# A change to a kernel

A Trainium2 kernel in raw Bass. Each change is traced through the code before it is run; then its result is given, and at the end why.

## The inputs

From the reference program:

~~~python
kernel_name = 'mk_conv_seq_d1_conv_nhwc128_r2_e515cf'
_drawn_inputs = setup_inputs
def setup_inputs(seed: int=0):
    np.random.seed(seed)
    _w = jnp.asarray
    def _rec_inputs():
        import jax
        import jax.numpy as jnp
        _gk = jax.random.key(seed)
        x = -0.0002928 + 1 * jax.random.normal(jax.random.fold_in(_gk, 1), (8, 32, 32, 64), jnp.float32)
        return x
    x = _rec_inputs()
    def _L0_conv_setup():
        import jax, jax.numpy as jnp
        import numpy as np
        GROUPS = 8
        EPS = 1e-05
        def group_norm(x, gamma, beta):
            B, H, W, C = x.shape
            g = GROUPS
            xg = x.reshape(B, H, W, g, C // g)
            mean = jnp.mean(xg, axis=(1, 2, 4), keepdims=True)
            var = jnp.var(xg, axis=(1, 2, 4), keepdims=True)
            xg = (xg - mean) / jnp.sqrt(var + EPS)
            return gamma * xg.reshape(B, H, W, C) + beta
        key = jax.random.key(seed)
        ks = jax.random.split(key, 6)
        B, H, W, C = (8, 32, 32, 64)
        s = 1.0 / np.sqrt(C)
        return {'x': jax.random.normal(ks[0], (B, H, W, C), jnp.float32), 'gamma': jnp.ones((C,), jnp.float32), 'beta': jnp.zeros((C,), jnp.float32), 'wq': jax.random.normal(ks[1], (C, C), jnp.float32) * s, 'bq': jnp.zeros((C,), jnp.float32), 'wk': jax.random.normal(ks[2], (C, C), jnp.float32) * s, 'bk': jnp.zeros((C,), jnp.float32), 'wv': jax.random.normal(ks[3], (C, C), jnp.float32) * s, 'bv': jnp.zeros((C,), jnp.float32), 'wp': jax.random.normal(ks[4], (C, C), jnp.float32) * s, 'bp': jnp.zeros((C,), jnp.float32)}
    _L0_conv_all = _L0_conv_setup()
    _L0_conv_in = {k: v for k, v in _L0_conv_all.items() if k in ('gamma', 'beta', 'wq', 'bq', 'wk', 'bk', 'wv', 'bv', 'wp', 'bp')}
    del _L0_conv_all
    return {'x': x, 'L0_conv_gamma': _L0_conv_in['gamma'], 'L0_conv_beta': _L0_conv_in['beta'], 'L0_conv_wq': _L0_conv_in['wq'], 'L0_conv_bq': _L0_conv_in['bq'], 'L0_conv_wk': _L0_conv_in['wk'], 'L0_conv_bk': _L0_conv_in['bk'], 'L0_conv_wv': _L0_conv_in['wv'], 'L0_conv_bv': _L0_conv_in['bv'], 'L0_conv_wp': _L0_conv_in['wp'], 'L0_conv_bp': _L0_conv_in['bp']}
def setup_inputs(seed=0):
    import zlib
    import numpy as np
    out = dict(_drawn_inputs(seed))
    spreads = {'L0_conv_gamma': (1.0, 0.2),
     'L0_conv_beta': (0.0, 0.1),
     'L0_conv_bq': (0.0, 0.562),
     'L0_conv_bk': (0.0, 0.8),
     'L0_conv_bv': (0.0, 0.1),
     'L0_conv_bp': (0.0, 0.1)}
    factors = {}
    for name, (base, spread) in spreads.items():
        noise = np.random.default_rng([zlib.crc32(name.encode()), seed]).standard_normal(out[name].shape)
        drawn = base * np.exp(spread * noise) if base else spread * noise
        out[name] = jnp.asarray(drawn.astype(out[name].dtype))
    for name, factor in factors.items():
        out[name] = (out[name] * factor).astype(out[name].dtype)
    return out
~~~

## The kernel

This version passes the check below. Parts that the changes do not touch are left out, as marked.

~~~python
import numpy as np
import concourse.bass as bass
from concourse import mybir
from contextlib import ExitStack
def attention_block(nc, x, bp, beta, packed_in, x_turned, out):
    fp32 = mybir.dt.float32
    fp32r = mybir.dt.float32r
    ALU = mybir.AluOpType
    ACT = mybir.ActivationFunctionType
    AX = mybir.AxisListType
    BATCH, HEIGHT, WIDTH, C = x.shape
    PIXELS = HEIGHT * WIDTH
    P = 128
    T = PIXELS // P
    HALF = PIXELS // 2
    PAIRS = T // 2
    DEN_TILES = 4
    ROWS = P // DEN_TILES
    SCALE = float(C) ** -0.5
    EPS = 1e-5
    RING = 3
    SUMS = T - 1
    DMA = 16
    COLUMNS = 5
    CONSTS = 2 * P + COLUMNS
    x_nat = x.rearrange("b h w c -> b (h w) c").rearrange("b (p t) c -> b p (t c)", p=P)
    out_nat = out.rearrange("b h w c -> b (h w) c").rearrange("b (p t) c -> b p (t c)", p=P)
    def in_all_partitions(v):
        return v.rearrange("(o c) -> o c", o=1).to_broadcast([P, C])
    ctx = ExitStack()
    with ctx:
        def sb(name, shape, dt=fp32):
            return ctx.enter_context(nc.sbuf_tensor(name, shape, dt))
        def ps(name, shape):
            return ctx.enter_context(nc.psum_tensor(name, shape, fp32))
        def sem(name):
            return ctx.enter_context(nc.semaphore(name))
        packed = sb("packed", [P, packed_in.shape[1]])
        identity = packed[:, 0:P]
# ... lines 40 to 42 left out
        wk2 = packed[:, CONSTS + P:CONSTS + 2 * P]
        w_v_turned = packed[0:C, CONSTS + 2 * P:CONSTS + 2 * P + C]
        w_p = packed[0:C, CONSTS + 2 * P + C:CONSTS + 3 * P]
        minus_identity = sb("minus_identity", [P, P])
        w_vp = sb("w_vp", [P, P])
        w_vp_s = [sb(f"w_vp_s{u}", [P, P]) for u in range(2)]
        ones = sb("ones", [P, P])
        minus_ones = sb("minus_ones", [P, P])
        guard = sb("guard", [P, P], fp32r)
# ... lines 52 to 59 left out
        x_T = [sb(f"x_T{z}", [P, HALF]) for z in range(BATCH)]
# ... lines 61 to 63 left out
        minus_mean = sb("minus_mean", [P, BATCH])
# ... lines 65 to 67 left out
        gain_col = sb("gain_col", [P, BATCH])
        chunk_max = sb("chunk_max", [P, BATCH, T])
# ... lines 70 to 72 left out
        xn = [sb(f"xn{u}", [P, HALF]) for u in range(2)]
# ... lines 74 to 89 left out
        scores = [ps(f"scores{u}", [P, PIXELS]) for u in range(2)]
        wide = ps("wide", [P, PIXELS])
        attn = ps("attn", [P, HALF])
        misc = ps("misc", [P, HALF])
        consts_loaded = sem("consts_loaded")
# ... lines 95 to 103 left out
        guard_done = sem("guard_done")
        half_done = sem("half_done")
        zeros_done = sem("zeros_done")
        rows_cleared = sem("rows_cleared")
        minus_identity_done = sem("minus_identity_done")
        biases_made = sem("biases_made")
        bias_qk_done = sem("bias_qk_done")
        w_vp_done = sem("w_vp_done")
# ... lines 112 to 115 left out
        sum_T_done = sem("sum_T_done")
        mean_made = sem("mean_made")
        first_mean_done = sem("first_mean_done")
        mean_done = sem("mean_done")
        squares_done = sem("squares_done")
        var_made = sem("var_made")
        var_eps_done = sem("var_eps_done")
# ... lines 123 to 128 left out
        xn_done = sem("xn_done")
        first_mean_row_made = sem("first_mean_row_made")
        rows_made = sem("rows_made")
        centred_done = sem("centred_done")
        scaled_done = sem("scaled_done")
        residual_done = sem("residual_done")
# ... lines 135 to 143 left out
        keys_done = sem("keys_done")
# ... lines 145 to 150 left out
        max_done = sem("max_done")
        maxT_made = sem("maxT_made")
        maxT_copied = sem("maxT_copied")
        scores_made = sem("scores_made")
# ... lines 155 to 169 left out
        def pixels(ap):
            return ap.rearrange("p (t c) -> p t c", t=T)
        def per_channel(ap):
            return ap.unsqueeze(1).to_broadcast([P, T, C])
        def exists(b):
            return b < BATCH
        def flip_of(b, i):
            return (i + 1) % 2 if b == 0 else i % 2
        def last_outcome(tt):
            return scores[tt // 2][:, tt % 2 * HALF:tt % 2 * HALF + P]
        MEAN_ROW = slice(2 * P, 2 * P + C)
        GAIN_ROW = slice(2 * P + C, 3 * P)
        FIRST_GAIN_ROW = slice(3 * P, 3 * P + C)
        BIAS_ROW = slice(3 * P + C, 4 * P)
        LAST = BATCH - 1
# ... lines 185 to 187 left out
            def load_turned(z):
                sp.dma_start(x_T[z][:, :], x_turned[z]).then_inc(xT_loaded[z], DMA)
            def load_x(z):
                sp.dma_start(values[z][:, :], x_nat[z]).then_inc(x_loaded[z], DMA)
            def place_max(p):
                sp.wait_ge(maxT_copied, p)
                if p <= 2:
                    sp.wait_ge(rows_cleared, 2)
                else:
                    sp.wait_ge(scores_made, T * (p - 1))
                for row in (0, C):
                    sp.dma_start(max_rows[p % 2][row:row + 1, :].bitcast(fp32).rearrange("o (t q) -> o t q", t=T),
                                 max_T[p % 2][:, :].bitcast(fp32)).then_inc(max_placed[p % 2], DMA)
            def store(b):
                sp.wait_ge(y_done, b + 1)
                sp.dma_start(out_nat[b], y_out[b % 2][:, :]).then_inc(y_stored[b % 2], DMA)
# ... lines 204 to 229 left out
        def _(pool):
            def rstd_of(z):
                pool.wait_ge(var_eps_done, z + 1)
                nc.gpsimd.tensor_tensor(rstd[:, z:z + 1], var_eps[:, z:z + 1], minus_half[:, :],
                                        ALU.pow).then_inc(rstd_done, 1)
            def first_steps(s):
                pool.wait_ge(keys_done, s + 1)
                nc.gpsimd.tensor_tensor(step[s][:, :], keys[s][:, P:HALF], keys[s][:, 0:HALF - P],
                                        ALU.subtract).then_inc(first_step_done, 1)
            def split_first(s):
                if s == 0:
                    pool.wait_ge(k_first_hi_done, 1)
                    pool.wait_ge(keys_done, 1)
                else:
                    pool.wait_ge(k_hi_done, s)
                if s >= RING:
                    pool.wait_ge(scores_made, T * (s - RING + 1))
                nc.gpsimd.tensor_tensor(first_lo[s % RING][:, :], keys[s % 2][:, 0:P],
                                        k_hi[s % RING][:, 0:P].bitcast(fp32), ALU.subtract).then_inc(first_lo_done, 1)
            def split_step(s):
                pool.wait_ge(step_hi_done, s + 1)
                nc.gpsimd.tensor_tensor(step_lo[s % RING][:, :], step[s % 2][:, :],
                                        step_hi[s % RING][:, :].bitcast(fp32), ALU.subtract).then_inc(step_lo_done, 1)
            def sum_probs(b, i):
                if i == 1:
                    pool.wait_ge(exp_done, T * b + 2)
                    if b >= 2:
                        pool.wait_ge(den_made, b - 1)
                    so_far = probs[0]
                else:
                    pool.wait_ge(exp_done, T * b + i + 1)
                    pool.wait_ge(sum_done, SUMS * b + i - 1)
                    so_far = prob_sum[b % 2]
                nc.gpsimd.tensor_tensor(prob_sum[b % 2][:, :], so_far[:, :], probs[i][:, :],
                                        ALU.add).then_inc(sum_done, 1)
# ... lines 265 to 268 left out
            rstd_of(0)
            pool.wait_ge(rows_loaded, 2 * DMA)
            nc.gpsimd.tensor_tensor(beta_bp[:, :], beta_all[:, :], bp_all[:, :], ALU.add).then_inc(beta_bp_done, 1)
            rstd_of(1)
            first_steps(0)
            split_first(0)
            for x_half in range(2):
                half = slice(x_half * HALF, (x_half + 1) * HALF)
                pool.wait_ge(q_first_done, x_half + 1)
                nc.gpsimd.tensor_tensor(q_lo[0][:, half], q_first[:, half], q_hi[0][:, half].bitcast(fp32),
                                        ALU.subtract).then_inc(q_first_lo_done, 1)
            split_step(0)
            first_steps(1)
            split_first(1)
            split_step(1)
            for b in range(LAST):
                s, z = b + 2, b + 3
                for i in range(1, T):
                    sum_probs(b, i)
                    if b == 0 and i == 1:
                        rstd_of(2)
                if exists(z):
                    rstd_of(z)
                if exists(s):
# ... lines 293 to 295 left out
        def _(act):
            def sum_turned(z):
                act.wait_ge(xT_loaded[z], DMA)
                if z > 1:
                    act.wait_ge(sum_T_done, z - 1)
                nc.scalar.activation(unused[0][:, :], x_T[z][:, :], ACT.Copy,
                                     accum_out=sum_T[:, z:z + 1]).then_inc(sum_T_done, 1)
            def copy_mean(z):
                act.wait_ge(mean_made, z + 1)
                if z == 3:
                    act.wait_ge(var_eps_done, z)
                if z > 3:
                    act.wait_ge(den_made, z - 3)
                nc.scalar.copy(minus_mean[:, z:z + 1], misc[:, 2 * P:2 * P + 1]).then_inc(mean_done, 1)
            def sum_squares(z):
                if z < 2:
                    act.wait_ge(first_mean_done, z + 1)
                else:
                    act.wait_ge(mean_done, z - 1)
                if z > 0:
                    act.wait_ge(squares_done, z)
                nc.scalar.activation(unused[1][:, :], x_T[z][:, :], ACT.Square, bias=minus_mean[:, z:z + 1],
                                     accum_out=square_sum[:, z:z + 1]).then_inc(squares_done, 1)
            def gain_of(s):
                act.wait_ge(rstd_done, s + 1)
                nc.scalar.activation(gain_col[:, s:s + 1], rstd[:, s:s + 1], ACT.Identity,
                                     scale=gamma_col).then_inc(gain_done, 1)
            def round_q(s, x_half, made_in):
                half = slice(x_half * HALF, (x_half + 1) * HALF)
                if x_half == 0:
                    act.wait_ge(q_made, s + 1)
                nc.scalar.activation(q_hi[s % RING][:, half], made_in, ACT.Identity,
                                     bias=bias_q[:, 0:1]).then_inc(q_hi_done, 1)
            def copy_keys(s, made_in):
                act.wait_ge(k_made, s + 1)
                if s == 0:
                    act.wait_ge(k_first_hi_done, 1)
                if s >= 2:
                    act.wait_ge(first_lo_done, s - 1)
                nc.scalar.activation(keys[s % 2][:, :], made_in, ACT.Identity,
                                     bias=bias_k[:, 0:1]).then_inc(keys_done, 1)
            def round_k(s):
                act.wait_ge(keys_done, s + 1)
                nc.scalar.copy(k_hi[s % RING][:, :], keys[s % 2][:, :]).then_inc(k_hi_done, 1)
            def round_step(s):
                if s < 2:
                    act.wait_ge(first_step_done, s + 1)
                else:
                    act.wait_ge(step_done, s - 1)
                nc.scalar.copy(step_hi[s % RING][:, :], step[s % 2][:, :]).then_inc(step_hi_done, 1)
            def exp_tile(b, i):
                act.wait_ge(scores_made, T * b + i + 1)
                if b > 0:
                    act.wait_ge(pv_done, T * (b - 1) + i + 1)
                    act.wait_ge(sum_done, SUMS * (b - 1) + max(i, 1))
                nc.scalar.activation(probs[i][:, :], scores[flip_of(b, i)][:, :], ACT.Exp,
                                     scale=SCALE).then_inc(exp_done, 1)
            def copy_attn(b):
                act.wait_ge(pv_done, T * b + T)
                if b >= 2:
                    act.wait_ge(y_made, b - 1)
                nc.scalar.copy(attn_T[b % 2][:, :], attn[:, :]).then_inc(attn_copied, 1)
            def copy_den(b, made_in):
                act.wait_ge(den_made, b + 1)
                if b >= 2:
                    act.wait_ge(den_turned, b - 1)
                nc.scalar.copy(den_rows[b % 2][:, :], made_in[:, 0:PIXELS // DEN_TILES]).then_inc(den_copied, 1)
            def scale_w_vp(b):
                if b >= 2:
                    act.wait_ge(y_made, b - 1)
                if b == 0:
                    act.wait_ge(first_gain_done, 1)
                else:
                    act.wait_ge(gain_done, b)
                nc.scalar.activation(w_vp_s[b % 2][:, :], w_vp[:, :], ACT.Identity,
                                     scale=gain_col[:, b:b + 1]).then_inc(w_vp_s_done, 1)
            act.wait_ge(ones_done, 1)
            nc.scalar.activation(table_use[:, :], ones[:, 0:1], ACT.Exp)
            act.wait_ge(consts_loaded, DMA)
            nc.scalar.activation(minus_identity[:, :], identity, ACT.Identity, scale=-1.0).then_inc(minus_identity_done, 1)
            sum_squares(0)
            sum_turned(1)
            act.wait_ge(biases_made, 1)
            act.wait_ge(zeros_done, 1)
            for rows in (slice(0, C), slice(C, P)):
                nc.scalar.copy(w_vp[rows, rows], wide[rows, 0:C]).then_inc(w_vp_done, 1)
            sum_squares(1)
            act.wait_ge(q_made, 1)
# ... lines 384 to 391 left out
            for x_half in range(2):
                half = slice(x_half * HALF, (x_half + 1) * HALF)
                act.wait_ge(q_hi_done, x_half + 1)
                nc.scalar.activation(q_first[:, half], scores[1][:, half], ACT.Identity,
                                     bias=bias_q[:, 0:1]).then_inc(q_first_done, 1)
            act.wait_ge(first_mean_done, 2)
            nc.scalar.activation(centred_T[:, :], x_T[1][:, :], ACT.Identity,
                                 bias=minus_mean[:, 1:2]).then_inc(centred_T_done, 1)
            act.wait_ge(centred_T_done, 1)
            act.wait_ge(gain_done, 1)
            nc.scalar.activation(xn[1][:, :], centred_T[:, :], ACT.Identity,
                                 scale=gain_col[:, 1:2]).then_inc(second_xn_done, 1)
            round_step(0)
            sum_turned(2)
            copy_keys(1, attn[:, :])
            round_k(1)
            copy_mean(2)
            round_q(1, 0, attn[:, :])
            round_q(1, 1, misc[:, :])
            round_step(1)
            for b in range(BATCH):
                s, z = b + 2, b + 3
                if b > 0:
                    copy_attn(b - 1)
                exp_tile(b, 0)
                if b == 0:
                    sum_squares(2)
                exp_tile(b, 1)
                if exists(z):
                    sum_turned(z)
                exp_tile(b, 2)
                if b > 0 and exists(s):
                    gain_of(s)
                exp_tile(b, 3)
                if exists(z):
                    copy_mean(z)
                if b == LAST:
                    scale_w_vp(b - 1)
                if b > 0:
                    copy_den(b - 1, misc)
                exp_tile(b, 4)
                if b == 0:
                    gain_of(s)
                if exists(z):
                    sum_squares(z)
                exp_tile(b, 5)
                if 0 < b < LAST:
                    scale_w_vp(b - 1)
# ... lines 440 to 461 left out
        def _(dve):
            def add_eps(z, minus_variance):
                dve.wait_ge(var_made, z + 1)
                if z >= 3:
                    dve.wait_ge(maxT_made, z - 2)
                nc.vector.tensor_scalar(var_eps[:, z:z + 1], minus_variance, -1.0, EPS, ALU.mult,
                                        ALU.add).then_inc(var_eps_done, 1)
            def normalise(s):
                dve.wait_ge(gain_done, s)
                dve.wait_ge(mean_done, s - 1)
                dve.wait_ge(q_made, s - 1)
                dve.wait_ge(k_made, s - 1)
                nc.vector.tensor_scalar(xn[s % 2][:, :], x_T[s][:, :], minus_mean[:, s:s + 1], gain_col[:, s:s + 1],
                                        ALU.add, ALU.mult).then_inc(xn_done, 1)
            def centre(s):
                dve.wait_ge(x_loaded[s], DMA)
                if s == 0:
                    dve.wait_ge(first_mean_row_made, 1)
                else:
                    dve.wait_ge(rows_made, s)
                    if s >= 2:
                        dve.wait_ge(den_turned, s - 1)
                nc.vector.tensor_tensor(pixels(values[s][:, :]), pixels(values[s][:, :]), per_channel(misc[:, MEAN_ROW]),
                                        ALU.add).then_inc(centred_done, 1)
            def scale(s):
                dve.wait_ge(rows_made, max(s, 1))
                dve.wait_ge(centred_done, s + 1)
                gain_row = misc[:, FIRST_GAIN_ROW if s == 0 else GAIN_ROW]
                nc.vector.tensor_tensor(pixels(residual[s][:, :]), pixels(values[s][:, :]), per_channel(gain_row),
                                        ALU.mult).then_inc(scaled_done, 1)
            def add_bias(s):
                dve.wait_ge(scaled_done, s + 1)
                nc.vector.tensor_tensor(pixels(residual[s][:, :]), pixels(residual[s][:, :]),
                                        per_channel(misc[:, BIAS_ROW]), ALU.add).then_inc(residual_done, 1)
            def split_q(s, x_half, made_in):
                half = slice(x_half * HALF, (x_half + 1) * HALF)
                dve.wait_ge(q_hi_done, 2 * s + x_half + 1)
                nc.vector.scalar_tensor_tensor(q_lo[s % RING][:, half], made_in, bias_q[:, 0:1],
                                               q_hi[s % RING][:, half].bitcast(fp32), ALU.add,
                                               ALU.subtract).then_inc(q_lo_done, 1)
            def key_steps(s):
                dve.wait_ge(keys_done, s + 1)
                dve.wait_ge(step_lo_done, s - 1)
                nc.vector.scalar_tensor_tensor(step[s % 2][:, :], scores[0][:, P:HALF], bias_k[:, 0:1],
                                               keys[s % 2][:, 0:HALF - P], ALU.add,
                                               ALU.subtract).then_inc(step_done, 1)
            def reduce_chunk(p, j, made_in):
                if not exists(p):
                    return
                dve.wait_ge(chunk_made, T * p + j + 1)
                nc.vector.reduce_max(chunk_max[:, p, j:j + 1], made_in[:, :], AX.X).then_inc(max_done, 1)
            def copy_maxT(p):
                dve.wait_ge(maxT_made, p)
                if p >= 3:
                    dve.wait_ge(max_placed[p % 2], 2 * DMA * ((p - 1) // 2))
                nc.vector.tensor_copy(max_T[p % 2][:, :], misc[0:T, 0:P]).then_inc(maxT_copied, 1)
            def invert(b, made_in):
                dve.wait_ge(den_turned, b + 1)
                turned = made_in[:, 0:2 * P:ROWS].rearrange("p (k a c) -> p k a c", k=2, a=2)
                nc.vector.reciprocal(inv_den[:, b, :].rearrange("p (c k a) -> p k a c", c=2, k=2),
                                     turned).then_inc(inv_done, 1)
            def divide(b):
                dve.wait_ge(y_made, b + 1)
                dve.wait_ge(inv_done, b + 1)
                nc.vector.tensor_tensor(pixels(misc[:, :]), pixels(misc[:, :]),
                                        inv_den[:, b, :].unsqueeze(2).to_broadcast([P, T, C]),
                                        ALU.mult).then_inc(y_mul_done, 1)
            def finish(b):
                dve.wait_ge(y_mul_done, b + 1)
                dve.wait_ge(residual_done, b + 1)
                if b >= 2:
                    dve.wait_ge(y_stored[b % 2], DMA * (b // 2))
                nc.vector.tensor_tensor(y_out[b % 2][:, :], misc[:, :], residual[b][:, :],
                                        ALU.add).then_inc(y_done, 1)
            def sum_last(b, i):
                if i == 1:
                    dve.wait_ge(exp_done, T * b + 2)
                    dve.wait_ge(den_made, b - 1)
                    so_far = probs[0]
                else:
                    dve.wait_ge(exp_done, T * b + i + 1)
                    dve.wait_ge(last_sum_done, i - 1)
                    so_far = prob_sum[b % 2]
                nc.vector.tensor_tensor(prob_sum[b % 2][:, :], so_far[:, :], probs[i][:, :],
                                        ALU.add).then_inc(last_sum_done, 1)
# ... lines 547 to 581 left out
            for b in range(LAST):
# ... lines 583 to 588 left out
                    finish(b - 2)
                reduce_chunk(p, 1, wide)
                reduce_chunk(p, 2, wide)
                if b == 0:
                    add_eps(2, misc[:, 2 * P + 1:2 * P + 2])
                elif exists(s):
                    normalise(s)
                reduce_chunk(p, 3, wide)
                reduce_chunk(p, 4, wide)
                if b == 0:
                    normalise(s)
                if b > 0:
                    invert(b - 1, misc)
                centre(p)
                if b == 0:
                    scale(0)
                reduce_chunk(p, 5, wide)
                if b == 0:
                    add_bias(0)
                scale(p)
                reduce_chunk(p, 6, wide)
                add_bias(p)
                reduce_chunk(p, 7, wide)
                if exists(z):
                    add_eps(z, misc[:, 2 * P:2 * P + 1])
# ... lines 614 to 642 left out
        def _(pe):
            def column_halves():
                return slice(0, C), slice(C, P)
            def group_mean(z, to):
                for cols in column_halves():
                    product = nc.tensor.matmul(to[cols, :], minus_mean_of_group[:, cols], sum_T[:, z:z + 1], start=True,
                                               stop=True)
                product.then_inc(mean_made, 1)
            def group_variance(z, to):
                for cols in column_halves():
                    product = nc.tensor.matmul(to[cols, :], minus_mean_of_group[:, cols], square_sum[:, z:z + 1],
                                               start=True, stop=True)
                product.then_inc(var_made, 1)
            def in_row(col, to):
                return nc.tensor.matmul(to, col.to_broadcast([C, P]), identity[0:C, 0:C], start=True, stop=True)
            def rows_of(p):
                if p == 1:
                    in_row(gain_col[0:C, 0:1], misc[:, FIRST_GAIN_ROW])
                in_row(minus_mean[0:C, p:p + 1], misc[:, MEAN_ROW])
                in_row(gain_col[0:C, p:p + 1], misc[:, GAIN_ROW])
                nc.tensor.matmul(misc[:, BIAS_ROW], identity[0:C, 0:1].to_broadcast([C, P]), bias_out[0:C, :], start=True,
                                 stop=True).then_inc(rows_made, 1)
            def project_k(s, to):
                for cols in column_halves():
                    product = nc.tensor.matmul(to[cols, :], wk2[:, cols], xn[s % 2][:, :], start=True, stop=True)
                product.then_inc(k_made, 1)
            def project_q(s, to):
                for x_half in range(2):
                    rows = slice(x_half * C, (x_half + 1) * C)
                    product = nc.tensor.matmul(to[x_half], wq2[rows, :], xn[s % 2][rows, :], start=True, stop=True)
                product.then_inc(q_made, 1)
            def max_chunk(p, j, to):
                chunk = slice(j * P, (j + 1) * P)
                for r in range(2):
                    rows, half = slice(r * C, (r + 1) * C), slice(r * HALF, (r + 1) * HALF)
                    product = nc.tensor.matmul(to[:, half], q_hi[p % RING][rows, chunk], k_hi[p % RING][rows, :],
                                               start=True, stop=True)
                product.then_inc(chunk_made, 1)
            def next_max_chunk(p, j):
                if not exists(p):
                    return
                if j == 0:
                    pe.wait_ge(q_hi_done, 2 * p + 2)
                    pe.wait_ge(k_hi_done, p)
                pe.wait_ge(max_done, T * p + j)
                max_chunk(p, j, wide)
            def transpose_max(p):
                pe.wait_ge(max_done, T * p + T)
                nc.tensor.matmul(misc[0:T, 0:P], chunk_max[:, p, :], identity, start=True,
                                 stop=True).then_inc(maxT_made, 1)
            def score_terms(b, i, terms, final):
                tt, flip = i // 2, flip_of(b, i)
                u = b % RING
                for x_half, r, term in [(x, x ^ flip, term) for term in terms for x in range(2)]:
                    rows, half = slice(r * C, (r + 1) * C), slice(x_half * HALF, (x_half + 1) * HALF)
                    queries = (q_hi[u], q_hi[u], q_lo[u], max_rows[b % 2])[term]
                    if tt == 0:
                        weights = (k_hi[u][rows, 0:P], first_lo[u][rows, :], k_hi[u][rows, 0:P], guard[rows, :])[term]
                    else:
                        tile = slice((tt - 1) * P, tt * P)
                        weights = (step_hi[u][rows, tile], step_lo[u][rows, tile], step_hi[u][rows, tile])[term]
                    product = nc.tensor.matmul(scores[flip][:, half], weights, queries[rows, half],
                                               start=(tt == 0 and term == 0), stop=(final and term == terms[-1]),
                                               skip_group_check=True)
                if final:
                    product.then_inc(scores_made, 1)
            def subtract_first_max(i, chunks):
                for j in chunks:
                    pe.wait_ge(max_done, j + 1)
                    product = nc.tensor.matmul(scores[flip_of(0, i)][:, j * P:(j + 1) * P],
                                               chunk_max[:, 0, j:j + 1].to_broadcast([P, P]), minus_identity[:, :],
                                               start=False, stop=(j == T - 1), skip_group_check=True)
                    if j == T - 1:
                        product.then_inc(scores_made, 1)
            def buffer_free(b, i):
                p = b + 1
                if i >= 2:
                    pe.wait_ge(exp_done, T * b + i - 1)
                elif b == 1:
                    pe.wait_ge(exp_done, T)
                else:
                    pe.wait_ge(exp_done, T * b + i - 1)
                if i == 0 and exists(p):
                    pe.wait_ge(keys_done, p + 1)
                    pe.wait_ge(step_done, p - 1)
                if i == 1 and exists(p):
                    pe.wait_ge(q_lo_done, 2 * p)
            def start_tile(b, i):
                if i == 0:
                    pe.wait_ge(first_lo_done, b + 1)
                    pe.wait_ge(q_lo_done, 2 * b)
                buffer_free(b, i)
                score_terms(b, i, (0, 1, 2), False)
            def subtract_max(b, i):
                if i == 0:
                    if b == 1:
                        pe.wait_ge(guard_done, 1)
                    pe.wait_ge(max_placed[b % 2], 2 * DMA * ((b + 1) // 2))
                score_terms(b, i, (3,), True)
            def next_tile(b, i):
                if i == 2:
                    pe.wait_ge(step_lo_done, b + 1)
                buffer_free(b, i)
                score_terms(b, i, (0, 1, 2), True)
            def weigh_values(b, i):
                tt, flip = i // 2, flip_of(b, i)
                pe.wait_ge(exp_done, T * b + i + 1)
                if i == 0:
                    pe.wait_ge(centred_done, b + 1)
                    if b > 0:
                        pe.wait_ge(attn_copied, b)
                    else:
                        pe.wait_ge(q_lo_done, 1)
                for x_half in range(2):
                    t = 2 * tt + (x_half ^ flip)
                    product = nc.tensor.matmul(attn[x_half * C:(x_half + 1) * C, :], values[b][:, t * C:(t + 1) * C],
                                               probs[i][:, x_half * HALF:(x_half + 1) * HALF], start=(i == 0),
                                               stop=(i == T - 1), skip_group_check=True)
                product.then_inc(pv_done, 1)
            def denominators(b, term, to):
                n = PIXELS // DEN_TILES
                for g in range(DEN_TILES):
                    product = nc.tensor.matmul(to[g * ROWS:(g + 1) * ROWS, 0:n], ones[:, 0:ROWS],
                                               term[:, g * n:(g + 1) * n], start=True, stop=True)
                product.then_inc(den_made, 1)
            def turn_denominators(b, to):
                pe.wait_ge(den_copied, b + 1)
                for k in range(2):
                    turned = nc.tensor.transpose(to[:, k * P:(k + 1) * P], den_rows[b % 2][:, k * P:(k + 1) * P], identity)
                turned.then_inc(den_turned, 1)
            def project_outcome(b):
                pe.wait_ge(attn_copied, b + 1)
                pe.wait_ge(w_vp_s_done, b + 1)
                for tt in range(PAIRS):
                    for cols in column_halves():
                        queries = slice(tt * P + cols.start, tt * P + cols.stop)
                        product = nc.tensor.matmul(misc[cols, tt * P:(tt + 1) * P], attn_T[b % 2][:, queries],
                                                   w_vp_s[b % 2][:, :], start=True, stop=True)
                product.then_inc(y_made, 1)
            def keep_warm(to, products):
                for _ in range(products):
                    nc.tensor.matmul(to[:, 0:P], ones[:, :], ones[:, :], start=True, stop=True)
            pe.wait_ge(ones_done, 1)
            keep_warm(scores[1], 6)
            pe.wait_ge(consts_loaded, DMA)
            pe.wait_ge(first_sum_done, 1)
            group_mean(0, attn[:, 0:1])
            keep_warm(scores[1], 1)
            pe.wait_ge(first_mean_done, 1)
            in_row(minus_mean[0:C, 0:1], misc[:, MEAN_ROW]).then_inc(first_mean_row_made, 1)
            keep_warm(scores[1], 1)
            pe.wait_ge(squares_done, 1)
            group_variance(0, attn[:, 1:2])
            pe.wait_ge(weights_loaded, DMA)
            for rows in column_halves():
                nc.tensor.matmul(wide[rows, 0:C], w_v_turned, w_p, start=True, stop=True)
            nc.tensor.matmul(wide[:, HALF:HALF + 1], wq2[0:C, :], beta_col[0:C, :], start=True, stop=True)
            nc.tensor.matmul(wide[:, HALF + 1:HALF + 2], wk2, beta_col, start=True, stop=True).then_inc(biases_made, 1)
            pe.wait_ge(sum_T_done, 1)
            group_mean(1, wide[:, HALF + 2:HALF + 3])
            pe.wait_ge(w_vp_done, 2)
            nc.tensor.matmul(wide[:, P:P + C], beta_col[0:C, :].to_broadcast([C, P]), w_vp[0:C, 0:C], start=True, stop=False)
            nc.tensor.matmul(wide[:, P:P + C], bv_col[0:C, :].to_broadcast([C, P]), w_p, start=False,
                             stop=True).then_inc(bias_out_made, 1)
            pe.wait_ge(var_eps_done, 1)
            pe.wait_ge(first_xn_done, 1)
            project_k(0, attn[:, :])
            project_q(0, (scores[1][:, 0:HALF], scores[1][:, HALF:PIXELS]))
            pe.wait_ge(first_mean_done, 2)
            pe.wait_ge(bias_qk_done, 2)
            pe.wait_ge(squares_done, 2)
            group_variance(1, wide[:, HALF + 3:HALF + 4])
            pe.wait_ge(q_chunk_done, 1)
# ... lines 816 to 827 left out
            max_chunk(0, 4, scores[0])
            pe.wait_ge(max_done, 4)
            max_chunk(0, 5, wide)
            pe.wait_ge(second_xn_done, 1)
            pe.wait_ge(keys_done, 1)
            project_k(1, attn[:, :])
            pe.wait_ge(max_done, 5)
            max_chunk(0, 6, scores[0])
            pe.wait_ge(q_first_done, 2)
            pe.wait_ge(q_first_lo_done, 2)
            pe.wait_ge(first_lo_done, 1)
            score_terms(0, 0, (0, 1, 2), False)
            pe.wait_ge(sum_T_done, 2)
            pe.wait_ge(centred_done, 1)
            group_mean(2, misc[:, 2 * P:2 * P + 1])
            pe.wait_ge(max_done, 6)
            max_chunk(0, 7, wide)
            pe.wait_ge(keys_done, 2)
            pe.wait_ge(mean_done, 1)
            project_q(1, (attn[:, :], misc[:, :]))
            pe.wait_ge(minus_identity_done, 1)
            subtract_first_max(0, range(0, 8))
            score_terms(0, 1, (0, 1, 2), False)
            next_max_chunk(1, 0)
            subtract_first_max(1, range(0, 8))
            for b in range(LAST):
                p, s, z = b + 1, b + 2, b + 3
                if b > 0:
# ... lines 856 to 867 left out
                elif b == 1:
                    pe.wait_ge(var_eps_done, 4)
                    pe.wait_ge(maxT_copied, 1)
                else:
                    pe.wait_ge(y_done, b - 1)
                if exists(z):
                    pe.wait_ge(sum_T_done, z)
                    group_mean(z, misc[:, 2 * P:2 * P + 1])
                if b == 0:
                    pe.wait_ge(squares_done, 3)
                    group_variance(2, misc[:, 2 * P + 1:2 * P + 2])
                if b > 0:
                    pe.wait_ge(sum_done, SUMS * b)
                    denominators(b - 1, prob_sum[(b - 1) % 2], misc)
# ... lines 882 to 885 left out
                if exists(z):
                    pe.wait_ge(mean_done, z - 1)
                if b == 0:
                    pe.wait_ge(bias_out_done, 1)
                    pe.wait_ge(var_eps_done, 3)
                else:
                    pe.wait_ge(den_copied, b)
                pe.wait_ge(gain_done, p)
                rows_of(p)
                if b > 0:
                    turn_denominators(b - 1, misc)
                weigh_values(b, 2)
                weigh_values(b, 3)
# ... lines 899 to 905 left out
                if exists(s):
                    pe.wait_ge(xn_done, s - 1)
                    pe.wait_ge(exp_done, T * b + T)
                    project_q(s, (scores[1][:, 0:HALF], scores[1][:, HALF:PIXELS]))
                    project_k(s, scores[0][:, 0:HALF])
                if p == LAST:
                    start_tile(p, 0)
                    start_tile(p, 1)
                pe.wait_ge(residual_done, p + 1)
                if b > 0:
                    pe.wait_ge(inv_done, b)
                if exists(z):
                    pe.wait_ge(squares_done, z + 1)
                    group_variance(z, misc[:, 2 * P:2 * P + 1])
                transpose_max(p)
# ... lines 921 to 962 left out
def kernel(**inputs):
# ... lines 964 to 970 left out
    identity = _np.eye(2 * channels, dtype=_np.float32)
# ... lines 972 to 987 left out
    for name in ("x", "bp", "beta", "packed", "x_turned"):
        arrays[f"in_{name}_dram"] = of[name]
        args.append(nc.dram_tensor(f"in_{name}_dram", of[name].shape, _mybir.dt.from_np(of[name].dtype),
                                   kind="ExternalInput").ap())
    shape = of["x"].shape
    out = nc.dram_tensor("out_0_dram", shape, _mybir.dt.float32, kind="ExternalOutput").ap()
# ... lines 994 to 997 left out
~~~

## The check

Each version is built for the chip and then run in the instruction-level simulator with its race detector on. The run must end, and the outputs must be finite and agree with the reference within bounds. A version can fail by a data race, a semaphore race, a deadlock, NaN or inf, wrong values, a read of memory that it has not written, or a refusal by the build. The simulator fills memory that was never written with NaN and refuses most reads of bytes that still belong to an earlier tile.

## Change 1, to the kernel above

~~~diff
--- before.py
+++ after.py
@@ -43,7 +43,7 @@
         wk2 = packed[:, CONSTS + P:CONSTS + 2 * P]
         w_v_turned = packed[0:C, CONSTS + 2 * P:CONSTS + 2 * P + C]
         w_p = packed[0:C, CONSTS + 2 * P + C:CONSTS + 3 * P]
-        minus_identity = sb("minus_identity", [P, P])
+        diag_max = sb("diag_max", [P, PIXELS], fp32r)
         w_vp = sb("w_vp", [P, P])
         w_vp_s = [sb(f"w_vp_s{u}", [P, P]) for u in range(2)]
         ones = sb("ones", [P, P])
@@ -105,7 +105,8 @@
         half_done = sem("half_done")
         zeros_done = sem("zeros_done")
         rows_cleared = sem("rows_cleared")
-        minus_identity_done = sem("minus_identity_done")
+        diag_done = sem("diag_done")
+        last_diag_done = sem("last_diag_done")
         biases_made = sem("biases_made")
         bias_qk_done = sem("bias_qk_done")
         w_vp_done = sem("w_vp_done")
@@ -277,15 +278,20 @@
                 pool.wait_ge(q_first_done, x_half + 1)
                 nc.gpsimd.tensor_tensor(q_lo[0][:, half], q_first[:, half], q_hi[0][:, half].bitcast(fp32),
                                         ALU.subtract).then_inc(q_first_lo_done, 1)
+            for j in range(T - 1):
+                pool.wait_ge(max_done, j + 1)
+                nc.gpsimd.tensor_tensor(diag_max[:, j * P:(j + 1) * P], identity,
+                                        chunk_max[:, 0, j:j + 1].to_broadcast([P, P]), ALU.mult).then_inc(diag_done, 1)
             split_step(0)
             first_steps(1)
             split_first(1)
-            split_step(1)
             for b in range(LAST):
                 s, z = b + 2, b + 3
                 for i in range(1, T):
                     sum_probs(b, i)
                     if b == 0 and i == 1:
+                        split_step(1)
+                    if b == 0 and i == 2:
                         rstd_of(2)
                 if exists(z):
                     rstd_of(z)
@@ -301,12 +307,11 @@
                 nc.scalar.activation(unused[0][:, :], x_T[z][:, :], ACT.Copy,
                                      accum_out=sum_T[:, z:z + 1]).then_inc(sum_T_done, 1)
             def copy_mean(z):
-                act.wait_ge(mean_made, z + 1)
-                if z == 3:
-                    act.wait_ge(var_eps_done, z)
+                act.wait_ge(mean_made, max(z, 3) + 1)
                 if z > 3:
                     act.wait_ge(den_made, z - 3)
-                nc.scalar.copy(minus_mean[:, z:z + 1], misc[:, 2 * P:2 * P + 1]).then_inc(mean_done, 1)
+                at = 2 * P + (1 if z == 2 else 0)
+                nc.scalar.copy(minus_mean[:, z:z + 1], misc[:, at:at + 1]).then_inc(mean_done, 1)
             def sum_squares(z):
                 if z < 2:
                     act.wait_ge(first_mean_done, z + 1)
@@ -371,8 +376,6 @@
                                      scale=gain_col[:, b:b + 1]).then_inc(w_vp_s_done, 1)
             act.wait_ge(ones_done, 1)
             nc.scalar.activation(table_use[:, :], ones[:, 0:1], ACT.Exp)
-            act.wait_ge(consts_loaded, DMA)
-            nc.scalar.activation(minus_identity[:, :], identity, ACT.Identity, scale=-1.0).then_inc(minus_identity_done, 1)
             sum_squares(0)
             sum_turned(1)
             act.wait_ge(biases_made, 1)
@@ -405,24 +408,29 @@
             sum_turned(2)
             copy_keys(1, attn[:, :])
             round_k(1)
-            copy_mean(2)
             round_q(1, 0, attn[:, :])
             round_q(1, 1, misc[:, :])
-            round_step(1)
+            act.wait_ge(consts_loaded, DMA)
+            act.wait_ge(max_done, T)
+            nc.scalar.activation(diag_max[:, HALF + 3 * P:PIXELS], identity, ACT.Identity,
+                                 scale=chunk_max[:, 0, T - 1:T]).then_inc(last_diag_done, 1)
             for b in range(BATCH):
                 s, z = b + 2, b + 3
                 if b > 0:
                     copy_attn(b - 1)
                 exp_tile(b, 0)
+                exp_tile(b, 1)
                 if b == 0:
-                    sum_squares(2)
-                exp_tile(b, 1)
+                    round_step(1)
                 if exists(z):
                     sum_turned(z)
                 exp_tile(b, 2)
                 if b > 0 and exists(s):
                     gain_of(s)
                 exp_tile(b, 3)
+                if b == 0:
+                    copy_mean(2)
+                    sum_squares(2)
                 if exists(z):
                     copy_mean(z)
                 if b == LAST:
@@ -430,10 +438,10 @@
                 if b > 0:
                     copy_den(b - 1, misc)
                 exp_tile(b, 4)
+                if exists(z):
+                    sum_squares(z)
                 if b == 0:
                     gain_of(s)
-                if exists(z):
-                    sum_squares(z)
                 exp_tile(b, 5)
                 if 0 < b < LAST:
                     scale_w_vp(b - 1)
@@ -471,8 +479,9 @@
                 dve.wait_ge(mean_done, s - 1)
                 dve.wait_ge(q_made, s - 1)
                 dve.wait_ge(k_made, s - 1)
-                nc.vector.tensor_scalar(xn[s % 2][:, :], x_T[s][:, :], minus_mean[:, s:s + 1], gain_col[:, s:s + 1],
-                                        ALU.add, ALU.mult).then_inc(xn_done, 1)
+                nc.vector.scalar_tensor_tensor(xn[s % 2][:, :], x_T[s][:, :], minus_mean[:, s:s + 1],
+                                               gain_col[:, s:s + 1].to_broadcast([P, HALF]), ALU.add,
+                                               ALU.mult).then_inc(xn_done, 1)
             def centre(s):
                 dve.wait_ge(x_loaded[s], DMA)
                 if s == 0:
@@ -484,7 +493,7 @@
                 nc.vector.tensor_tensor(pixels(values[s][:, :]), pixels(values[s][:, :]), per_channel(misc[:, MEAN_ROW]),
                                         ALU.add).then_inc(centred_done, 1)
             def scale(s):
-                dve.wait_ge(rows_made, max(s, 1))
+                dve.wait_ge(rows_made, 2 if s == 0 else s)
                 dve.wait_ge(centred_done, s + 1)
                 gain_row = misc[:, FIRST_GAIN_ROW if s == 0 else GAIN_ROW]
                 nc.vector.tensor_tensor(pixels(residual[s][:, :]), pixels(values[s][:, :]), per_channel(gain_row),
@@ -589,24 +598,24 @@
                     finish(b - 2)
                 reduce_chunk(p, 1, wide)
                 reduce_chunk(p, 2, wide)
-                if b == 0:
-                    add_eps(2, misc[:, 2 * P + 1:2 * P + 2])
-                elif exists(s):
+                if b > 0 and exists(s):
                     normalise(s)
                 reduce_chunk(p, 3, wide)
                 reduce_chunk(p, 4, wide)
                 if b == 0:
-                    normalise(s)
+                    add_eps(2, misc[:, 0:1])
                 if b > 0:
                     invert(b - 1, misc)
                 centre(p)
-                if b == 0:
+                if b == 1:
                     scale(0)
                 reduce_chunk(p, 5, wide)
-                if b == 0:
+                if b == 1:
                     add_bias(0)
                 scale(p)
                 reduce_chunk(p, 6, wide)
+                if b == 0:
+                    normalise(s)
                 add_bias(p)
                 reduce_chunk(p, 7, wide)
                 if exists(z):
@@ -656,7 +665,7 @@
             def in_row(col, to):
                 return nc.tensor.matmul(to, col.to_broadcast([C, P]), identity[0:C, 0:C], start=True, stop=True)
             def rows_of(p):
-                if p == 1:
+                if p == 2:
                     in_row(gain_col[0:C, 0:1], misc[:, FIRST_GAIN_ROW])
                 in_row(minus_mean[0:C, p:p + 1], misc[:, MEAN_ROW])
                 in_row(gain_col[0:C, p:p + 1], misc[:, GAIN_ROW])
@@ -706,14 +715,12 @@
                                                skip_group_check=True)
                 if final:
                     product.then_inc(scores_made, 1)
-            def subtract_first_max(i, chunks):
-                for j in chunks:
-                    pe.wait_ge(max_done, j + 1)
-                    product = nc.tensor.matmul(scores[flip_of(0, i)][:, j * P:(j + 1) * P],
-                                               chunk_max[:, 0, j:j + 1].to_broadcast([P, P]), minus_identity[:, :],
-                                               start=False, stop=(j == T - 1), skip_group_check=True)
-                    if j == T - 1:
-                        product.then_inc(scores_made, 1)
+            def subtract_first_max(i, h):
+                half = slice(h * HALF, (h + 1) * HALF)
+                product = nc.tensor.matmul(scores[flip_of(0, i)][:, half], guard[:, :], diag_max[:, half], start=False,
+                                           stop=True, skip_group_check=True)
+                if h == 1:
+                    product.then_inc(scores_made, 1)
             def buffer_free(b, i):
                 p = b + 1
                 if i >= 2:
@@ -783,14 +790,11 @@
                 for _ in range(products):
                     nc.tensor.matmul(to[:, 0:P], ones[:, :], ones[:, :], start=True, stop=True)
             pe.wait_ge(ones_done, 1)
-            keep_warm(scores[1], 6)
+            keep_warm(scores[1], 8)
             pe.wait_ge(consts_loaded, DMA)
             pe.wait_ge(first_sum_done, 1)
             group_mean(0, attn[:, 0:1])
-            keep_warm(scores[1], 1)
-            pe.wait_ge(first_mean_done, 1)
-            in_row(minus_mean[0:C, 0:1], misc[:, MEAN_ROW]).then_inc(first_mean_row_made, 1)
-            keep_warm(scores[1], 1)
+            keep_warm(scores[1], 4)
             pe.wait_ge(squares_done, 1)
             group_variance(0, attn[:, 1:2])
             pe.wait_ge(weights_loaded, DMA)
@@ -804,6 +808,8 @@
             nc.tensor.matmul(wide[:, P:P + C], beta_col[0:C, :].to_broadcast([C, P]), w_vp[0:C, 0:C], start=True, stop=False)
             nc.tensor.matmul(wide[:, P:P + C], bv_col[0:C, :].to_broadcast([C, P]), w_p, start=False,
                              stop=True).then_inc(bias_out_made, 1)
+            in_row(minus_mean[0:C, 0:1], misc[:, MEAN_ROW]).then_inc(first_mean_row_made, 1)
+            keep_warm(scores[1], 1)
             pe.wait_ge(var_eps_done, 1)
             pe.wait_ge(first_xn_done, 1)
             project_k(0, attn[:, :])
@@ -837,19 +843,22 @@
             pe.wait_ge(q_first_lo_done, 2)
             pe.wait_ge(first_lo_done, 1)
             score_terms(0, 0, (0, 1, 2), False)
-            pe.wait_ge(sum_T_done, 2)
+            pe.wait_ge(keys_done, 2)
             pe.wait_ge(centred_done, 1)
-            group_mean(2, misc[:, 2 * P:2 * P + 1])
+            project_q(1, (attn[:, :], misc[:, :]))
             pe.wait_ge(max_done, 6)
             max_chunk(0, 7, wide)
-            pe.wait_ge(keys_done, 2)
-            pe.wait_ge(mean_done, 1)
-            project_q(1, (attn[:, :], misc[:, :]))
-            pe.wait_ge(minus_identity_done, 1)
-            subtract_first_max(0, range(0, 8))
+            pe.wait_ge(guard_done, 1)
+            pe.wait_ge(diag_done, PAIRS)
+            subtract_first_max(0, 0)
+            pe.wait_ge(max_done, 7)
             score_terms(0, 1, (0, 1, 2), False)
+            subtract_first_max(1, 0)
+            pe.wait_ge(diag_done, T - 1)
+            pe.wait_ge(last_diag_done, 1)
+            subtract_first_max(0, 1)
             next_max_chunk(1, 0)
-            subtract_first_max(1, range(0, 8))
+            subtract_first_max(1, 1)
             for b in range(LAST):
                 p, s, z = b + 1, b + 2, b + 3
                 if b > 0:
@@ -870,12 +879,12 @@
                     pe.wait_ge(maxT_copied, 1)
                 else:
                     pe.wait_ge(y_done, b - 1)
+                if b == 0:
+                    pe.wait_ge(sum_T_done, 2)
+                    group_mean(2, misc[:, 2 * P + 1:2 * P + 2])
                 if exists(z):
                     pe.wait_ge(sum_T_done, z)
                     group_mean(z, misc[:, 2 * P:2 * P + 1])
-                if b == 0:
-                    pe.wait_ge(squares_done, 3)
-                    group_variance(2, misc[:, 2 * P + 1:2 * P + 2])
                 if b > 0:
                     pe.wait_ge(sum_done, SUMS * b)
                     denominators(b - 1, prob_sum[(b - 1) % 2], misc)
@@ -887,11 +896,13 @@
                     pe.wait_ge(mean_done, z - 1)
                 if b == 0:
                     pe.wait_ge(bias_out_done, 1)
-                    pe.wait_ge(var_eps_done, 3)
                 else:
                     pe.wait_ge(den_copied, b)
                 pe.wait_ge(gain_done, p)
                 rows_of(p)
+                if b == 0:
+                    pe.wait_ge(squares_done, 3)
+                    group_variance(2, misc[:, 0:1])
                 if b > 0:
                     turn_denominators(b - 1, misc)
                 weigh_values(b, 2)
~~~

### Trace

1. Hunks in order.
 - SBUF: `minus_identity` (512 B per partition) goes and `diag_max` [128, 1024] fp32r (4096 B) comes.
 - Semaphores: `minus_identity_done` is replaced by `diag_done` and `last_diag_done`.
 - Pool: seven `diag_max` products are added before `split_step(0)`; `split_step(1)` and `rstd_of(2)` move into the b=0 sums.
 - ACT: `copy_mean(2)`, `sum_squares(2)` and `round_step(1)` move into b=0; the early `consts_loaded` wait moves down; the last `diag_max` chunk is added; `gain_of` and `sum_squares(z)` swap places.
 - DVE: `normalise` becomes `scalar_tensor_tensor`; `scale` waits on a different `rows_made`; `add_eps(2)` reads `misc[:, 0:1]`; `scale(0)` and `add_bias(0)` go to b=1; `normalise(2)` moves later.
 - PE: FIRST_GAIN_ROW is made at p=2; `subtract_first_max` uses `guard` and `diag_max`; warm-up counts change; the first mean row, `project_q(1)`, `group_mean(2)` and `group_variance(2)` move.

2. Does `diag_max` hold what the product needs, before it is read? Pool writes columns j*128 for j=0..6, each after `pool.wait_ge(max_done, j + 1)`. ACT writes `HALF + 3 * P:PIXELS` = 896..1023 after `max_done` 8. PE waits `diag_done` 4 for columns 0..511, then `diag_done` 7 and `last_diag_done` 1 for 512..1023. Each byte is written before its read. Two engines use two semaphores, so no wait can be met by mixed increments.

3. Is the arithmetic kept? In `score_terms`, term 3 multiplies `guard` by rows holding the max to subtract it, so `guard` must act as minus one. Then `guard.T @ diag_max` gives minus the max of query q in every row. Rounding to fp32r shifts a query's whole column alike, which the softmax cancels. Both operands are fp32r, and each half is 512 fp32, one bank. With `start=False` it accumulates on bits set by term 0, as the Trainium skill's PSUM page describes. The writer of `guard` is in left-out lines; `pe.wait_ge(guard_done, 1)` stands before the read.

4. Can the removed ACT wait on `consts_loaded` expose `identity`? The new ACT read has its own `act.wait_ge(consts_loaded, DMA)`. Pool's read of `identity` follows `max_done`, which follows PE chunks issued after PE's `consts_loaded` wait. Ordered.

5. Does the moved first mean row read an unwritten `minus_mean[0:C, 0:1]`? Its `first_mean_done` wait is gone, but PE has passed `pe.wait_ge(squares_done, 1)`, and ACT's `sum_squares(0)` itself waits `first_mean_done` 1. Chained. `centre(0)` still waits `first_mean_row_made`, and the PE waits ahead of that row are `squares_done`, `weights_loaded`, `sum_T_done` and `w_vp_done`, none of them needing `centre(0)`.

6. Can the prologue lock? Pool needs `max_done` 7 before `split_step(0)`. Chunk 6 needs `max_done` 5, `second_xn_done` and `keys_done` 1, none of which needs a later Pool step. `project_q(1)` needs `keys_done` 2 (ACT `copy_keys(1)` after `k_made` 2) and `centred_done` 1, so `attn` and the mean row have been read. Chunk 7 follows it on PE. ACT's `round_q(1, …)` needs only `q_made` 2, then ACT waits `max_done` 8. Before `score_terms(0, 1, …)` overwrites chunk 6 in `scores[0]`, PE waits `max_done` 7. The left-out DVE lines cannot be traced, but every visible supplier precedes its consumer.

7. Pool and ACT at b=0: `sum_probs(0, 1)` needs `exp_done` 2; `split_step(1)` then needs `step_hi_done` 2, and `round_step(1)` comes right after `exp_tile(0, 1)`. `round_step(1)` needs `first_step_done` 2, from Pool before its loop. No cycle there.

8. `misc` at b=0: `group_mean(2)` writes column 257 (`mean_made` 3) and `group_mean(3)` column 256 (`mean_made` 4). `copy_mean(2)` and `copy_mean(3)` both wait for 4, so ACT reads after both writes. PE waits `mean_done` 2 before `rows_of(1)`. `group_variance(2, misc[:, 0:1])` follows the rows on PE, and DVE's `add_eps(2)` waits `var_made` 3, ahead of `centre(1)` in DVE's order. `sum_squares(2)` waits `mean_done` 1, which `copy_mean(2)` supplies just above it. No bank overlap shows.

9. The `scale` and `add_bias` move: do the counting waits still match the new order? The only printed increment of `scaled_done` is in `scale`: one per call. `add_bias(s)` has `dve.wait_ge(scaled_done, s + 1)`. In the old b=0 trip DVE ran `centre(1)`, `scale(0)` (1), `add_bias(0)` needing 1, `scale(1)` (2), `add_bias(1)` needing 2.

10. In the new b=0 trip p=1. `centre(1)` raises `centred_done` to 2. `if b == 1: scale(0)` is skipped, as is `add_bias(0)`. `scale(1)` waits `rows_made` 1 and `centred_done` 2, both met, and raises `scaled_done` to 1. Then come reduce 6, `normalise(2)`, and `add_bias(1)`, which waits `scaled_done` >= 2. The value is 1.

11. Can anything else bring the second increment? `scale(0)` is now in the b=1 trip of the same DVE stream, behind the blocked wait. The old order called `scale(0)` exactly once, at b=0, and needed 2 from 0 and 1 together, so no left-out call could have made a spare count without being an extra scaling of a tile. DVE waits on itself for ever.

12. PE confirms the stop: at b=0 it waits `pe.wait_ge(residual_done, p + 1)` = 2. Even past step 10, only `add_bias(1)` would have raised `residual_done`, to 1. That is a second shortfall from the same move.

13. Remaining places. FIRST_GAIN_ROW written at p=2 agrees with `scale(0)` at b=1 waiting `rows_made` 2. For `normalise`, SBUF operands with a per-partition scalar and a broadcast second input are legal. SBUF grows by 3584 B; the total cannot be formed from the printed lines.

14. Weighing: nothing before DVE's `add_bias(1)` shows a race or an unwritten read in the printed lines. The block at that wait holds on every schedule, since `scaled_done` can reach only 1 before it. The forecast is that the run will stop in the first loop trip, with DVE at `scaled_done` >= 2 and PE at `residual_done` >= 2.

Verdict before the run: it deadlocks (chance of passing: 3 in 100).

### Result

The version deadlocked.

~~~text
DeadlockException: Deadlock detected!
simulate(): machine quiescent with 13 timeline(s) still parked — deadlock:
  Core 0: DVE waits for an instruction of its own.
  Core 0: DVE is stuck at I-921 (TensorTensor, kernel.py:503): scaled_done (Sem156) is 1 and must be >= 2. DVE I-959 (TensorTensor, kernel.py:499) would add 1, but comes 21 instructions after this wait, on the same engine; 6 more instructions would add to it.
  Core 0: ACT is stuck at I-441 (TensorCopy, kernel.py:350): step_done (Sem169) is 0 and must be >= 1. DVE I-933 (TensorScalarPtr, kernel.py:514) would add 1, but comes 7 instructions after I-921, where DVE is stuck; 5 more instructions would add to it.
  Core 0: PL is stuck at I-187 (TensorTenso
~~~

## Trying a fix

Steps 10 to 12 found it: `add_bias(1)` is I-921, waiting for `scaled_done` 2 at 1, with `scale(0)` as I-959 behind it. Step 12's `residual_done` shortfall needs the same recount, and `finish(0)` accepts tile 1's increment as its own.

~~~diff
--- before.py
+++ after.py
@@ -500,5 +500,5 @@
                                         ALU.mult).then_inc(scaled_done, 1)
             def add_bias(s):
-                dve.wait_ge(scaled_done, s + 1)
+                dve.wait_ge(scaled_done, s + 1 if s > 1 else 2 - s)
                 nc.vector.tensor_tensor(pixels(residual[s][:, :]), pixels(residual[s][:, :]),
                                         per_channel(misc[:, BIAS_ROW]), ALU.add).then_inc(residual_done, 1)
@@ -538,5 +538,5 @@
             def finish(b):
                 dve.wait_ge(y_mul_done, b + 1)
-                dve.wait_ge(residual_done, b + 1)
+                dve.wait_ge(residual_done, max(b + 1, 2))
                 if b >= 2:
                     dve.wait_ge(y_stored[b % 2], DMA * (b // 2))
@@ -923,5 +923,5 @@
                     start_tile(p, 0)
                     start_tile(p, 1)
-                pe.wait_ge(residual_done, p + 1)
+                pe.wait_ge(residual_done, p + 1 if b > 0 else 1)
                 if b > 0:
                     pe.wait_ge(inv_done, b)
~~~

The order is now tile 1, tile 0, tile 2, so `add_bias(1)` needs 1, `add_bias(0)` needs 2, and later counts stay. PE needs `residual_done` 1 in the first trip, which still follows DVE's reads of `misc`; `finish(0)` needs 2. No space is added. The main risk is a left-out wait on `residual_done` that expects 2 early, or a race in the moved `misc` work that the deadlock hid. Chance of passing: 77 in 100.

The patched version passed the check.

The pass confirms that the three recounted waits together clear the deadlock and that nothing behind it fails the check; it does not prove any one hunk alone, and the patched version was not run on a chip. The patch cures the fault. It adds no instruction and gives up no part of the change: tile 0 stays in the second trip. The `finish` hunk also mends a stale count that the deadlock hid.

## Why change 1 failed

The deciding rule comes from the code and the message: an engine cannot pass a wait whose count can be reached only with an increment that it issues later itself. The Trainium skill's PSUM page calls the VectorE queue strict FIFO, and its page on hangs lists unsatisfiable semaphore waits as a cause, so a chip would hang too (not run). Before the change, tile 0's `scale` and `add_bias` ran ahead of tile 1's in the same trip, which protected these waits.

The trace in hindsight. The verdict before the run was right. Steps 9 to 11 decided it, and they hold.

Step 5 is false in its list, "the PE waits ahead of that row are `squares_done`, `weights_loaded`, `sum_T_done` and `w_vp_done`": `ones_done`, `consts_loaded` and `first_sum_done` also stand ahead, so there are seven. The chain to `first_mean_done` stands.

Step 12's second shortfall is real in the code; the patched version waits for 1 there. The trace missed the stale count in `finish`.

Step 1 is false where it says that `sum_squares(2)` and `rstd_of(2)` move into b=0: both were already in the b=0 trip and only move later within it. The verdict does not rest on this.

Step 3 inferred the value of `guard` from its use in `score_terms`, since its writers are left out, and step 6 rested partly on left-out DVE lines. The patched version's pass settles the second for the simulator.

To carry over. When a change reorders tiles whose completion semaphore is a running count, recount every wait on that semaphore, and on those fed by it, in the new issue order on the incrementing engine; `s + 1` is the count of tile `s` itself only where exactly `s` tiles are counted before it. A count above the tile's own can lock when the missing increment lies behind the wait, and a count below it can let the reader through early.
